# First hand-synchronised Bass kernel for two residual graph layers with layer norm: on-chip FP8 mask, split-precision aggregation, and a second phase that reuses the staging arena

A Trainium2 kernel in raw Bass, reviewed for correctness before it was run.

## The reference

~~~python
import numpy as np
import jax
import jax.numpy as jnp
def _softmax(x, axis=-1):
    return jax.nn.softmax(x, axis=axis)
def _gelu(x):
    return jax.nn.gelu(x, approximate=True)
def _silu(x):
    return jax.nn.silu(x)
def _sigmoid(x):
    return jax.nn.sigmoid(x)
def _layernorm(x, axis=-1, eps=1e-05):
    m = jnp.mean(x, axis=axis, keepdims=True)
    v = jnp.var(x, axis=axis, keepdims=True)
    return (x - m) / jnp.sqrt(v + eps)
def _scatter_add(tgt, idx, src, axis=0):
    return tgt.at[idx].add(src)
def _segment_sum(src, seg, n):
    return jax.ops.segment_sum(src, seg, n)
kernel_name = 'mk_adj_resnorm_d2_adj_r2_5184ae'
def setup_inputs(seed: int=0):
    np.random.seed(seed)
    _w = jnp.asarray
    def _rec_inputs():
        import jax
        import jax.numpy as jnp
        _gk = jax.random.key(seed)
        x = -0.0002928 + 1 * jax.random.normal(jax.random.fold_in(_gk, 1), (4096, 256), jnp.float32)
        _a = jax.random.bernoulli(jax.random.fold_in(_gk, 2), 0.000976562, (4096, 4096))
        adj = _a.astype(jnp.int32)
        return (x, adj)
    x, adj = _rec_inputs()
    def _L0_gnn_setup():
        import jax, jax.numpy as jnp
        import numpy as np
        N = 4096
        D_IN = 256
        D_OUT = 256
        key = jax.random.key(seed)
        k1, k2, k3, k4 = jax.random.split(key, 4)
        node_feats = jax.random.normal(k1, (N, D_IN), dtype=jnp.float32)
        adj_matrix = jax.random.randint(k2, (N, N), 0, 2, dtype=jnp.int32)
        w_self = jax.random.normal(k3, (D_OUT, D_IN), dtype=jnp.float32) * D_IN ** (-0.5)
        w_neigh = jax.random.normal(k4, (D_OUT, D_IN), dtype=jnp.float32) * D_IN ** (-0.5)
        return {'node_feats': node_feats, 'adj_matrix': adj_matrix, 'w_self': w_self, 'w_neigh': w_neigh}
    _L0_gnn_all = _L0_gnn_setup()
    _L0_gnn_in = {k: v for k, v in _L0_gnn_all.items() if k in ('w_self', 'w_neigh')}
    del _L0_gnn_all
    def _L1_gnn_setup():
        import jax, jax.numpy as jnp
        import numpy as np
        N, D_IN, D_OUT = (4096, 256, 256)
        key = jax.random.key(seed)
        ks = jax.random.split(key, 8)
        scale_in = 1.0 / np.sqrt(D_IN)
        scale_cat = 1.0 / np.sqrt(2 * D_OUT)
        return {'x': jax.random.normal(ks[0], (N, D_IN), dtype=jnp.float32), 'adj': jax.random.randint(ks[1], (N, N), 0, 2, dtype=jnp.int32), 'W_self': jax.random.uniform(ks[2], (D_IN, D_OUT), jnp.float32, -scale_in, scale_in), 'b_self': jax.random.uniform(ks[3], (D_OUT,), jnp.float32, -scale_in, scale_in), 'W_nb': jax.random.uniform(ks[4], (D_IN, D_OUT), jnp.float32, -scale_in, scale_in), 'b_nb': jax.random.uniform(ks[5], (D_OUT,), jnp.float32, -scale_in, scale_in), 'W_comb': jax.random.uniform(ks[6], (2 * D_OUT, D_OUT), jnp.float32, -scale_cat, scale_cat), 'b_comb': jax.random.uniform(ks[7], (D_OUT,), jnp.float32, -scale_cat, scale_cat)}
    _L1_gnn_all = _L1_gnn_setup()
    _L1_gnn_in = {k: v for k, v in _L1_gnn_all.items() if k in ('W_self', 'b_self', 'W_nb', 'b_nb', 'W_comb', 'b_comb')}
    del _L1_gnn_all
    return {'x': x, 'adj': adj, 'L0_gnn_w_self': _L0_gnn_in['w_self'], 'L0_gnn_w_neigh': _L0_gnn_in['w_neigh'], 'L1_gnn_W_self': _L1_gnn_in['W_self'], 'L1_gnn_b_self': _L1_gnn_in['b_self'], 'L1_gnn_W_nb': _L1_gnn_in['W_nb'], 'L1_gnn_b_nb': _L1_gnn_in['b_nb'], 'L1_gnn_W_comb': _L1_gnn_in['W_comb'], 'L1_gnn_b_comb': _L1_gnn_in['b_comb']}
def reference(x, adj, L0_gnn_w_self, L0_gnn_w_neigh, L1_gnn_W_self, L1_gnn_b_self, L1_gnn_W_nb, L1_gnn_b_nb, L1_gnn_W_comb, L1_gnn_b_comb):
    import jax
    import jax.numpy as jnp
    def _L0_gnn_ref(node_feats, adj_matrix, w_self, w_neigh):
        import jax, jax.numpy as jnp
        import numpy as np
        N = 4096
        D_IN = 256
        D_OUT = 256
        adj_f = adj_matrix.astype(node_feats.dtype)
        s = adj_f @ node_feats[:, 0]
        has_neigh = jnp.sum(adj_matrix, axis=1) > 0
        s = jnp.where(has_neigh, s, jnp.zeros_like(s))
        neigh_term = s[:, None] * jnp.sum(w_neigh, axis=1)[None, :]
        return jax.nn.relu(node_feats @ w_self.T + neigh_term)
    def _L1_gnn_ref(x, adj, W_self, b_self, W_nb, b_nb, W_comb, b_comb):
        import jax, jax.numpy as jnp
        import numpy as np
        N, D_IN, D_OUT = (4096, 256, 256)
        mask = (adj > 0).astype(x.dtype)
        deg = jnp.sum(mask, axis=1, keepdims=True)
        agg = mask @ x / jnp.maximum(deg, 1.0)
        self_f = x @ W_self + b_self
        nb_f = agg @ W_nb + b_nb
        combined = jnp.concatenate([self_f, nb_f], axis=-1)
        out = combined @ W_comb + b_comb
        return jax.nn.relu(out)
    x = _layernorm(x + _L0_gnn_ref(x, adj, L0_gnn_w_self, L0_gnn_w_neigh), axis=-1)
    x = _layernorm(x + _L1_gnn_ref(x, adj, L1_gnn_W_self, L1_gnn_b_self, L1_gnn_W_nb, L1_gnn_b_nb, L1_gnn_W_comb, L1_gnn_b_comb), axis=-1)
    return x
_drawn_inputs = setup_inputs
def setup_inputs(seed=0):
    import zlib
    import numpy as np
    out = dict(_drawn_inputs(seed))
    spreads = {}
    factors = {'L1_gnn_b_self': 6.279, 'L1_gnn_b_nb': 5.302, 'L1_gnn_b_comb': 3.203}
    for name, (base, spread) in spreads.items():
        noise = np.random.default_rng([zlib.crc32(name.encode()), seed]).standard_normal(out[name].shape)
        drawn = base * np.exp(spread * noise) if base else spread * noise
        out[name] = jnp.asarray(drawn.astype(out[name].dtype))
    for name, factor in factors.items():
        out[name] = (out[name] * factor).astype(out[name].dtype)
    return out
~~~

## The kernel

A first version; none has passed the check yet.

The kernel reads the int32 adjacency once, turns it into an FP8 0/1 mask that stays in SBUF, and runs layer 0 group by group while the mask streams in. The normalised features are scaled by 2^11 and kept as FP16 high and low parts, so the neighbour sums of layer 1 run as FP16 by FP8 matmuls and start before layer 0 has finished. Partial sums are parked in mask bytes that are no longer needed. A second phase adds the self and neighbour terms, normalises, and stores through two alternating output buffers.

~~~python
from contextlib import ExitStack
import concourse.bass as bass
from concourse import mybir
from concourse.alu_op_type import AluOpType as ALU
ACT = mybir.ActivationFunctionType
F32 = mybir.dt.float32
F16 = mybir.dt.float16
BF16 = mybir.dt.bfloat16
FP8 = mybir.dt.float8e4
I32 = mybir.dt.int32
U8 = mybir.dt.uint8
P = 128
N = 4096
D = 256
DH = D // P
IW = 512
GROUPS = N // IW
TPG = IW // P
JT = N // P
CT = 2
CHUNKS = JT // CT
SLOTS = 4
SCALE = 2.0 ** 11
EPS = 1e-5
ONE_FP8 = 56.0
SREP = 32
BN = 6
def build(nc, adjT, xtile, xT, xcol, w0T, wnT, wsT, wbT, wc, bcol, bcomb, ident_d, comb_d, sel_d, out):
    with ExitStack() as ctx:
        def sb(name, shape, dt):
            return ctx.enter_context(nc.sbuf_tensor(name, shape, dt))
        def sem(name):
            return ctx.enter_context(nc.semaphore(name))
        mask = sb("mask", [P, GROUPS * JT * IW], U8)
        mask8 = mask[:, :].bitcast(FP8)
        part32 = mask[:, :].bitcast(F32)
        ROW32 = JT * IW // 4
        x1hl = sb("x1hl", [P, JT * 2 * D], F16)
        ARENA = 8192
        arena = sb("arena", [P, ARENA], F32)
        SLOTW = CT * IW
        stage = [arena[:, k * SLOTW:(k + 1) * SLOTW].bitcast(I32) for k in range(SLOTS)]
        GD = TPG * D
        x0 = arena[:, SLOTS * SLOTW:SLOTS * SLOTW + GD]
        x0T = arena[:, SLOTS * SLOTW + GD:SLOTS * SLOTW + 2 * GD]
        x1s = arena[:, SLOTS * SLOTW + 2 * GD:SLOTS * SLOTW + 3 * GD]
        aggT = [arena[:, k * DH * IW:(k + 1) * DH * IW] for k in range(2)]
        x1f = [arena[:, 2 * GD + k * GD:3 * GD + k * GD] for k in range(2)]
        z = [arena[:, 4 * GD + k * GD:5 * GD + k * GD] for k in range(2)]
        x1T = arena[:, 6 * GD:7 * GD]
        selfb = [arena[:, 7 * GD + k * D:7 * GD + (k + 1) * D] for k in range(2)]
        w0 = sb("w0", [P, DH * D], F32)
        wself = sb("wself", [P, DH * D], F32)
        wnb = sb("wnb", [P, DH * D], F32)
        wnsum = sb("wnsum", [P, D], F32)
        bias3 = sb("bias3", [3, D], BF16)
        ones3 = sb("ones3", [3, P], BF16)
        ident = sb("ident", [P, P], F32)
        comb = sb("comb", [P, 2], F32)
        xs = sb("xs", [P, JT * SREP], BF16)
        xc = sb("xc", [P, JT], F32)
        srow = sb("srow", [P, IW], F32)
        sdeg = sb("sdeg", [P, 2 * TPG], F32)
        scol = sb("scol", [P, TPG], F32)
        dmax = sb("dmax", [P, TPG], F32)
        rdeg = sb("rdeg", [P, JT], F32)
        stats = sb("stats", [P, TPG * BN], F32)
        mv = sb("mv", [P, TPG * 2], F32)
        ve = sb("ve", [P, TPG], F32)
        sd = sb("sd", [P, TPG], F32)
        r0 = sb("r0", [P, TPG], F32)
        rt = sb("rt", [P, TPG], F32)
        rstd = sb("rstd", [P, TPG], F32)
        raw = x1hl[:, 12 * 2 * D:].bitcast(F32)
        wn_r = raw[:, 0:DH * D]
        ws_r = raw[:, DH * D:2 * DH * D]
        wb_r = raw[:, 2 * DH * D:3 * DH * D]
        wc_r = raw[:, 3 * DH * D:5 * DH * D]
        bc_r = raw[:, 5 * DH * D:5 * DH * D + 12]
        ones_r = raw[:, 5 * DH * D + 12:5 * DH * D + 12 + P]
        bcomb_r = raw[0:3, 6 * DH * D:6 * DH * D + D]
        bsum = raw[0:3, 6 * DH * D + D:6 * DH * D + 2 * D]
        brem = raw[0:3, 7 * DH * D:7 * DH * D + D]
        bacc = raw[0:3, 7 * DH * D + D:7 * DH * D + 2 * D]
        sel = raw[0:3, 8 * DH * D:8 * DH * D + 3]
        bpart = x1hl[0:3, 10 * 2 * D:10 * 2 * D + D].bitcast(BF16)
        xrem = raw[:, 9 * DH * D:9 * DH * D + JT]
        def ps(name, banks):
            return ctx.enter_context(nc.psum_tensor(name, [P, banks * 512], F32))
        acc0 = ps("acc0", 2)
        work = ps("work", 2)
        fin = ps("fin", 2)
        psS = ps("psS", 1)
        psX = ps("psX", 1)
        names = """const_in b_in raw_in adj0 adj1 adj2 adj3 x0_in x0T_in ones_set xs_ready
            wprod_ready wprod_taken bias_ready mask_ready l0_ready s_ready srow_ready comb_ready
            comb_taken scol_ready guard_in rdeg_ready pre_ready u_ready st_ready mv_ready ve_ready sd_ready
            r_steps rstd_ready x1s_ready hi_ready lo_ready sum_ready part_ready acc0_ready
            x1f_ready xt_ready x1T_ready agg_ready sum2_ready fin_ready selfb_ready v_ready z_ready st2_ready
            mv2_ready ve2_ready sd2_ready r2_steps rstd2_ready out_ready out_done prep dmax_ready""".split()
        S = {n: sem(n) for n in names}
        adj_in = [S["adj%d" % k] for k in range(SLOTS)]
        block = ctx.enter_context(nc.Block())
        @block.sync
        def _(sp):
            def load(chunk, slot):
                sp.dma_start(stage[slot], adjT[bass.ds(chunk, 1), :, :].rearrange("c p n -> p (c n)")
                             ).then_inc(adj_in[slot], 16)
            for s in range(SLOTS):
                load(s, s)
            with sp.Fori(1, GROUPS * CHUNKS // SLOTS) as m:
                for s in range(SLOTS):
                    sp.wait_ge(S["mask_ready"], m * SLOTS + (s + 1 - SLOTS))
                    load(m * SLOTS + s, s)
            for n, g in enumerate(FINAL_ORDER):
                sp.wait_ge(S["out_ready"], TPG * (n + 1))
                sp.dma_start(out[g], z[n % 2]).then_inc(S["out_done"], 16)
            sp.wait_ge(S["out_done"], 16 * GROUPS)
        @block.gpsimd
        def _(pool):
            pool.dma_start(x0T, xT[0]).then_inc(S["x0T_in"], 16)
            pool.dma_start(x0, xtile[0]).then_inc(S["x0_in"], 16)
            with pool.Fori(1, GROUPS) as g:
                pool.wait_ge(S["l0_ready"], g)
                pool.dma_start(x0T, xT[bass.ds(g, 1)].rearrange("c p n -> p (c n)")).then_inc(S["x0T_in"], 16)
                pool.wait_ge(S["x1s_ready"], TPG * g)
                pool.dma_start(x0, xtile[bass.ds(g, 1)].rearrange("c p n -> p (c n)")).then_inc(S["x0_in"], 16)
            for n, g in enumerate(FINAL_ORDER):
                if n == 0:
                    pool.wait_ge(S["lo_ready"], JT)
                if n >= 2:
                    pool.wait_ge(S["z_ready"], TPG * (n - 1))
                    pool.wait_ge(S["xt_ready"], 2 * (n - 1))
                for k in range(TPG):
                    o = (g * TPG + k) * 2 * D
                    nc.gpsimd.tensor_tensor(x1f[n % 2][:, k * D:(k + 1) * D], x1hl[:, o:o + D],
                                            x1hl[:, o + D:o + 2 * D], ALU.add).then_inc(S["x1f_ready"], 1)
        @block.scalar
        def _(act):
            act.dma_start(xc[:, :], xcol).then_inc(S["const_in"], 16)
            act.dma_start(w0[:, :], w0T).then_inc(S["const_in"], 16)
            act.dma_start(ident[:, :], ident_d).then_inc(S["const_in"], 16)
            act.dma_start(comb[:, :], comb_d).then_inc(S["const_in"], 16)
            act.dma_start(wn_r, wnT).then_inc(S["raw_in"], 16)
            act.dma_start(ws_r, wsT).then_inc(S["raw_in"], 16)
            act.dma_start(wb_r, wbT).then_inc(S["raw_in"], 16)
            act.dma_start(wc_r, wc).then_inc(S["raw_in"], 16)
            act.dma_start(bc_r, bcol).then_inc(S["raw_in"], 16)
            act.dma_start(bcomb_r, bcomb).then_inc(S["b_in"], 16)
            act.dma_start(sel, sel_d).then_inc(S["b_in"], 16)
            act.wait_ge(S["wprod_ready"], 1)
            nc.scalar.copy(wnsum[:, :], acc0[:, 0:D]).then_inc(S["wprod_taken"], 1)
            act.wait_ge(S["wprod_ready"], 2)
            nc.scalar.copy(wself[:, :], work[:, 0:DH * D]).then_inc(S["wprod_taken"], 1)
            act.wait_ge(S["wprod_ready"], 3)
            nc.scalar.copy(wnb[:, :], work[:, 512:512 + DH * D]).then_inc(S["wprod_taken"], 1)
            def partial(g):
                act.wait_ge(S["sum_ready"], g)
                nc.scalar.copy(part32[:, bass.ds(g * ROW32, DH * IW)], work[:, :]).then_inc(S["part_ready"], 1)
            def layer0(g):
                act.wait_ge(S["s_ready"], g + 1)
                nc.scalar.copy(srow[:, :], psS[:, :]).then_inc(S["srow_ready"], 1)
                act.wait_ge(S["ve_ready"], g + 1)
                nc.scalar.activation(sd[:, :], ve[:, :], ACT.Sqrt).then_inc(S["sd_ready"], 1)
                for k in range(TPG):
                    act.wait_ge(S["x1s_ready"], g * TPG + k + 1)
                    nc.scalar.copy(x1hl[:, bass.ds((g * TPG + k) * 2 * D, D)],
                                   x1s[:, k * D:(k + 1) * D]).then_inc(S["hi_ready"], 1)
            layer0(0)
            layer0(1)
            with act.Fori(2, GROUPS) as g:
                partial(g - 1)
                layer0(g)
            def transposed(n):
                for h in range(2):
                    act.wait_ge(S["xt_ready"], 2 * n + h + 1)
                    if n >= 1 and h == 0:
                        act.wait_ge(S["fin_ready"], TPG * n)
                    if n == 0 and h == 0:
                        act.wait_ge(S["lo_ready"], JT)
                    bank = psS if h == 0 else psX
                    nc.scalar.copy(x1T[:, h * 512:(h + 1) * 512], bank[:, :]).then_inc(S["x1T_ready"], 1)
            def self_parts(n):
                for k in range(TPG):
                    t = n * TPG + k
                    act.wait_ge(S["fin_ready"], t + 1)
                    if t >= 2:
                        act.wait_ge(S["v_ready"], t - 1)
                    nc.scalar.copy(selfb[t % 2], fin[:, (t % 2) * 512 + D:(t % 2) * 512 + 2 * D]
                                   ).then_inc(S["selfb_ready"], 1)
                act.wait_ge(S["ve2_ready"], n + 1)
                nc.scalar.activation(sd[:, :], ve[:, :], ACT.Sqrt).then_inc(S["sd2_ready"], 1)
            for n in range(GROUPS):
                transposed(n)
                self_parts(n)
        @block.vector
        def _(dve):
            nc.vector.memset(xs[:, :], 0.0).then_inc(S["prep"], 1)
            nc.vector.memset(ones3[:, :], 1.0).then_inc(S["ones_set"], 1)
            nc.vector.memset(ones_r, 1.0).then_inc(S["ones_set"], 1)
            xsv = xs[:, :].rearrange("p (j c) -> p c j", c=SREP)
            dve.wait_ge(S["const_in"], 64)
            dve.wait_ge(S["prep"], 1)
            nc.vector.tensor_copy(xsv[:, 0, :], xc[:, :]).then_inc(S["prep"], 1)
            dve.wait_ge(S["prep"], 2)
            nc.vector.tensor_tensor(xc[:, :], xc[:, :], xsv[:, 0, :], ALU.subtract).then_inc(S["prep"], 1)
            dve.wait_ge(S["prep"], 3)
            nc.vector.tensor_copy(xsv[:, 1, :], xc[:, :]).then_inc(S["prep"], 1)
            dve.wait_ge(S["prep"], 4)
            nc.vector.tensor_tensor(xc[:, :], xc[:, :], xsv[:, 1, :], ALU.subtract).then_inc(S["prep"], 1)
            dve.wait_ge(S["prep"], 5)
            nc.vector.tensor_copy(xsv[:, 2, :], xc[:, :]).then_inc(S["xs_ready"], 1)
            nc.vector.memset(xsv[:, 3, :], 1.0).then_inc(S["xs_ready"], 1)
            dve.wait_ge(S["b_in"], 32)
            dve.wait_ge(S["wprod_ready"], 4)
            nc.vector.tensor_tensor(bsum, psX[0:3, 0:D], bcomb_r, ALU.add).then_inc(S["prep"], 1)
            dve.wait_ge(S["prep"], 6)
            nc.vector.tensor_scalar(brem, bsum, SCALE, None, ALU.mult).then_inc(S["prep"], 1)
            dve.wait_ge(S["prep"], 7)
            nc.vector.tensor_copy(bpart, brem).then_inc(S["prep"], 1)
            dve.wait_ge(S["prep"], 8)
            nc.vector.tensor_scalar(bacc, bpart, sel[:, 0:1], None, ALU.mult).then_inc(S["prep"], 1)
            for m in range(1, 3):
                dve.wait_ge(S["prep"], 4 * m + 5)
                nc.vector.tensor_tensor(brem, brem, bpart, ALU.subtract).then_inc(S["prep"], 1)
                dve.wait_ge(S["prep"], 4 * m + 6)
                nc.vector.tensor_copy(bpart, brem).then_inc(S["prep"], 1)
                dve.wait_ge(S["prep"], 4 * m + 7)
                nc.vector.scalar_tensor_tensor(out=bacc, in0=bpart, scalar=sel[:, m:m + 1], in1=bacc,
                                               op0=ALU.mult, op1=ALU.add).then_inc(S["prep"], 1)
                dve.wait_ge(S["prep"], 4 * m + 8)
                nc.vector.tensor_copy(bias3[:, :], bacc).then_inc(S["prep"], 1)
            dve.wait_ge(S["prep"], 17)
            def to_mask(g, c):
                slot = c % SLOTS
                dve.wait_ge(adj_in[slot], g * (16 * CHUNKS // SLOTS) + 16 * (c // SLOTS + 1))
                nc.vector.tensor_scalar(mask[:, bass.ds(g * (JT * IW) + c * CT * IW, CT * IW)], stage[slot],
                                        0.0, ONE_FP8, ALU.is_gt, ALU.mult).then_inc(S["mask_ready"], 1)
            def degrees(g):
                dve.wait_ge(S["comb_ready"], g + 1)
                nc.vector.tensor_copy(sdeg[:, :], psX[:, 0:2 * TPG]).then_inc(S["comb_taken"], 1)
                dve.wait_ge(S["comb_taken"], g + 1)
                sv = sdeg[:, :].rearrange("p (k c) -> p c k", c=2)
                nc.vector.scalar_tensor_tensor(out=scol[:, :], in0=sv[:, 1, :], scalar=0.0, in1=sv[:, 0, :],
                                               op0=ALU.is_gt, op1=ALU.mult).then_inc(S["scol_ready"], 1)
                nc.vector.tensor_scalar(dmax[:, :], sv[:, 1, :], 1.0, None, ALU.max).then_inc(S["dmax_ready"], 1)
            def pre_act(g, k):
                if k == 0:
                    dve.wait_ge(S["l0_ready"], g + 1)
                    dve.wait_ge(S["scol_ready"], g + 1)
                nc.vector.scalar_tensor_tensor(out=x1s[:, k * D:(k + 1) * D], in0=wnsum[:, :],
                                               scalar=scol[:, k:k + 1], in1=fin[:, k * D:(k + 1) * D],
                                               op0=ALU.mult, op1=ALU.add).then_inc(S["pre_ready"], 1)
            def residual(g, k):
                if k == 0:
                    dve.wait_ge(S["x0_in"], g * 16 + 16)
                dve.wait_ge(S["pre_ready"], g * TPG + k + 1)
                nc.vector.scalar_tensor_tensor(out=x0[:, k * D:(k + 1) * D], in0=x1s[:, k * D:(k + 1) * D],
                                               scalar=0.0, in1=x0[:, k * D:(k + 1) * D],
                                               op0=ALU.max, op1=ALU.add).then_inc(S["u_ready"], 1)
            def moments(src, k, value, count, done, last):
                dve.wait_ge(value, count)
                nc.vector.bn_stats(stats[:, k * BN:(k + 1) * BN], src).then_inc(done, 1)
                dve.wait_ge(done, count)
                nc.vector.bn_aggr(mv[:, 2 * k:2 * k + 2], stats[:, k * BN:(k + 1) * BN]).then_inc(last, 1)
            mean = mv[:, :].rearrange("p (k c) -> p c k", c=2)[:, 0, :]
            var = mv[:, :].rearrange("p (k c) -> p c k", c=2)[:, 1, :]
            def inv_std(g, gain, eps, mv_s, ve_s, sd_s, steps, done):
                dve.wait_ge(mv_s, g * TPG + TPG)
                nc.vector.tensor_scalar(ve[:, :], var, eps, None, ALU.add).then_inc(ve_s, 1)
                dve.wait_ge(sd_s, g + 1)
                nc.vector.reciprocal(r0[:, :], sd[:, :]).then_inc(steps, 1)
                dve.wait_ge(steps, g * 4 + 1)
                nc.vector.tensor_tensor(rt[:, :], r0[:, :], r0[:, :], ALU.mult).then_inc(steps, 1)
                dve.wait_ge(steps, g * 4 + 2)
                nc.vector.tensor_tensor(rt[:, :], rt[:, :], ve[:, :], ALU.mult).then_inc(steps, 1)
                dve.wait_ge(steps, g * 4 + 3)
                nc.vector.tensor_scalar(rt[:, :], rt[:, :], -0.5, 1.5, ALU.mult, ALU.add).then_inc(steps, 1)
                dve.wait_ge(steps, g * 4 + 4)
                nc.vector.scalar_tensor_tensor(out=rstd[:, :], in0=r0[:, :], scalar=gain, in1=rt[:, :],
                                               op0=ALU.mult, op1=ALU.mult).then_inc(done, 1)
            def layer0_norm(g):
                inv_std(g, SCALE, EPS, S["mv_ready"], S["ve_ready"], S["sd_ready"], S["r_steps"],
                        S["rstd_ready"])
                dve.wait_ge(S["dmax_ready"], g + 1)
                nc.vector.reciprocal(rdeg[:, bass.ds(g * TPG, TPG)], dmax[:, :]).then_inc(S["rdeg_ready"], 1)
                dve.wait_ge(S["rstd_ready"], g + 1)
                for k in range(TPG):
                    nc.vector.tensor_scalar(x1s[:, k * D:(k + 1) * D], x0[:, k * D:(k + 1) * D],
                                            mv[:, 2 * k:2 * k + 1], rstd[:, k:k + 1], ALU.subtract, ALU.mult
                                            ).then_inc(S["x1s_ready"], 1)
                for k in range(TPG):
                    dve.wait_ge(S["hi_ready"], g * TPG + k + 1)
                    o = (g * TPG + k) * 2 * D
                    nc.vector.tensor_tensor(x1hl[:, bass.ds(o + D, D)], x1s[:, k * D:(k + 1) * D],
                                            x1hl[:, bass.ds(o, D)], ALU.subtract).then_inc(S["lo_ready"], 1)
            dve.wait_ge(S["wprod_taken"], 1)
            with dve.Fori(0, GROUPS) as g:
                for c in range(CHUNKS):
                    to_mask(g, c)
                degrees(g)
                for k in range(TPG):
                    pre_act(g, k)
                for k in range(TPG):
                    residual(g, k)
                for k in range(TPG):
                    moments(x0[:, k * D:(k + 1) * D], k, S["u_ready"], g * TPG + k + 1, S["st_ready"],
                            S["mv_ready"])
                layer0_norm(g)
            def gather(n, g):
                if n >= 2:
                    dve.wait_ge(S["fin_ready"], TPG * (n - 1))
                if g == GROUPS - 1:
                    dve.wait_ge(S["sum_ready"], g)
                    dve.wait_ge(S["lo_ready"], JT)
                    nc.vector.tensor_copy(aggT[n % 2], work[:, :]).then_inc(S["agg_ready"], 1)
                elif g == 0:
                    dve.wait_ge(S["acc0_ready"], 1)
                    nc.vector.tensor_copy(aggT[n % 2], acc0[:, :]).then_inc(S["agg_ready"], 1)
                else:
                    dve.wait_ge(S["sum2_ready"], g)
                    dve.wait_ge(S["part_ready"], g)
                    bank = work if g % 2 else acc0
                    nc.vector.tensor_tensor(aggT[n % 2], bank[:, :], part32[:, g * ROW32:g * ROW32 + DH * IW],
                                            ALU.add).then_inc(S["agg_ready"], 1)
            def layer1(n, g):
                zn = z[n % 2]
                if n >= 2:
                    dve.wait_ge(S["out_done"], 16 * (n - 1))
                for k in range(TPG):
                    t = n * TPG + k
                    dve.wait_ge(S["selfb_ready"], t + 1)
                    if t == 0:
                        dve.wait_ge(S["rdeg_ready"], GROUPS)
                    nc.vector.scalar_tensor_tensor(
                        out=zn[:, k * D:(k + 1) * D], in0=fin[:, (t % 2) * 512:(t % 2) * 512 + D],
                        scalar=rdeg[:, g * TPG + k:g * TPG + k + 1], in1=selfb[t % 2],
                        op0=ALU.mult, op1=ALU.add).then_inc(S["v_ready"], 1)
                    dve.wait_ge(S["v_ready"], t + 1)
                    dve.wait_ge(S["x1f_ready"], t + 1)
                    nc.vector.scalar_tensor_tensor(
                        out=zn[:, k * D:(k + 1) * D], in0=zn[:, k * D:(k + 1) * D], scalar=0.0,
                        in1=x1f[n % 2][:, k * D:(k + 1) * D], op0=ALU.max, op1=ALU.add
                    ).then_inc(S["z_ready"], 1)
                for k in range(TPG):
                    moments(zn[:, k * D:(k + 1) * D], k, S["z_ready"], n * TPG + k + 1, S["st2_ready"],
                            S["mv2_ready"])
            def layer1_norm(n):
                zn = z[n % 2]
                inv_std(n, 1.0, EPS * SCALE * SCALE, S["mv2_ready"], S["ve2_ready"], S["sd2_ready"],
                        S["r2_steps"], S["rstd2_ready"])
                dve.wait_ge(S["rstd2_ready"], n + 1)
                for k in range(TPG):
                    nc.vector.tensor_scalar(zn[:, k * D:(k + 1) * D], zn[:, k * D:(k + 1) * D],
                                            mv[:, 2 * k:2 * k + 1], rstd[:, k:k + 1], ALU.subtract, ALU.mult
                                            ).then_inc(S["out_ready"], 1)
            gather(0, FINAL_ORDER[0])
            gather(1, FINAL_ORDER[1])
            for n, g in enumerate(FINAL_ORDER):
                layer1(n, g)
                layer1_norm(n)
                if n + 2 < GROUPS:
                    gather(n + 2, FINAL_ORDER[n + 2])
        @block.tensor
        def _(pe):
            mm = nc.tensor.matmul
            def fold(dst, lhs, rhs0):
                for h in range(DH):
                    for m in range(DH):
                        last = mm(dst[:, h * D:(h + 1) * D], lhs[:, m * D + h * P:m * D + (h + 1) * P],
                                  wc_r[:, (rhs0 + m) * D:(rhs0 + m + 1) * D], start=(m == 0), stop=(m == DH - 1))
                last.then_inc(S["wprod_ready"], 1)
            pe.wait_ge(S["ones_set"], 2)
            pe.wait_ge(S["raw_in"], 80)
            for m in range(DH):
                last = mm(acc0[:, 0:D], ones_r, wn_r[:, m * D:(m + 1) * D], start=(m == 0), stop=(m == DH - 1))
            last.then_inc(S["wprod_ready"], 1)
            fold(work[:, 0:512], ws_r, 0)
            fold(work[:, 512:1024], wb_r, DH)
            for m in range(2 * DH):
                last = mm(psX[0:3, 0:D], bc_r[:, 3 * m:3 * m + 3], wc_r[:, m * D:(m + 1) * D],
                          start=(m == 0), stop=(m == 2 * DH - 1))
            last.then_inc(S["wprod_ready"], 1)
            def layer0_products(g):
                pe.wait_ge(S["x0T_in"], 16 * (g + 1))
                if g == 0:
                    pe.wait_ge(S["const_in"], 64)
                else:
                    pe.wait_ge(S["pre_ready"], TPG * g)
                for k in range(TPG):
                    for h in range(DH):
                        last = mm(fin[:, k * D:(k + 1) * D], x0T[:, h * IW + k * P:h * IW + (k + 1) * P],
                                  w0[:, h * D:(h + 1) * D], start=(h == 0), stop=(h == DH - 1))
                last.then_inc(S["l0_ready"], 1)
            def neighbour_sums(g):
                if g == 0:
                    pe.wait_ge(S["xs_ready"], 2)
                else:
                    pe.wait_ge(S["srow_ready"], g)
                for j in range(JT):
                    if j % CT == 0:
                        pe.wait_ge(S["mask_ready"], g * CHUNKS + j // CT + 1)
                    q = j % 4 * SREP
                    last = mm(psS[q:q + SREP, :], xs[:, j * SREP:(j + 1) * SREP],
                              mask8[:, (g * JT + j) * IW:(g * JT + j + 1) * IW],
                              start=(j < 4), stop=(j >= JT - 4), tile_position=(0, q))
                last.then_inc(S["s_ready"], 1)
            def columns(g):
                pe.wait_ge(S["srow_ready"], g + 1)
                if g == 0:
                    pe.wait_ge(S["prep"], 6)
                else:
                    pe.wait_ge(S["comb_taken"], g)
                for k in range(TPG):
                    last = mm(psX[:, 2 * k:2 * k + 2], srow[:, k * P:(k + 1) * P], comb[:, :],
                              start=True, stop=True)
                last.then_inc(S["comb_ready"], 1)
            def aggregate(dst, g, j, start, stop):
                for part in range(2):
                    for h in range(DH):
                        o = (j * 2 + part) * D + h * P
                        last = mm(dst[:, h * IW:(h + 1) * IW], x1hl[:, o:o + P],
                                  mask8[:, (g * JT + j) * IW:(g * JT + j + 1) * IW],
                                  start=(start and part == 0), stop=(stop and part == 1))
                return last
            for g in range(GROUPS):
                layer0_products(g)
                neighbour_sums(g)
                if g == 0:
                    columns(0)
                    pe.wait_ge(S["wprod_taken"], 3)
                else:
                    if g >= 2:
                        pe.wait_ge(S["part_ready"], g - 1)
                    for j in range(TPG * g):
                        if j == TPG // 2:
                            columns(g)
                        aggregate(work, g, j, j == 0, False)
                    for k in range(TPG):
                        pe.wait_ge(S["lo_ready"], TPG * g + k + 1)
                        last = aggregate(work, g, TPG * g + k, False, k == TPG - 1)
                    last.then_inc(S["sum_ready"], 1)
                for k in range(TPG):
                    pe.wait_ge(S["lo_ready"], TPG * g + k + 1)
                    j = TPG * g + k
                    last = aggregate(acc0, 0, j, j == 0, j == JT - 1)
            last.then_inc(S["acc0_ready"], 1)
            def turn_x1(n):
                for h in range(2):
                    bank = psS if h == 0 else psX
                    if n >= 1:
                        pe.wait_ge(S["x1T_ready"], 2 * (n - 1) + h + 1)
                    elif h == 1:
                        pe.wait_ge(S["comb_taken"], GROUPS)
                    pe.wait_ge(S["x1f_ready"], TPG * n + 2 * h + 2)
                    for q in range(4):
                        k, f = 2 * h + q // 2, q % 2
                        last = nc.tensor.transpose(bank[:, q * P:(q + 1) * P],
                                                   x1f[n % 2][:, k * D + f * P:k * D + (f + 1) * P], ident[:, :])
                    last.then_inc(S["xt_ready"], 1)
            def layer1_products(n):
                pe.wait_ge(S["agg_ready"], n + 1)
                if n == 0:
                    pe.wait_ge(S["prep"], 17)
                    pe.wait_ge(S["ones_set"], 2)
                for k in range(TPG):
                    t = n * TPG + k
                    b = (t % 2) * 512
                    if t >= 2:
                        pe.wait_ge(S["v_ready"], t - 1)
                    else:
                        pe.wait_ge(S["pre_ready"], TPG * GROUPS)
                    for h in range(DH):
                        mm(fin[:, b:b + D], aggT[n % 2][:, h * IW + k * P:h * IW + (k + 1) * P],
                           wnb[:, h * D:(h + 1) * D], start=(h == 0), stop=(h == DH - 1))
                    mm(fin[:, b + D:b + 2 * D], ones3[:, :], bias3[:, :], start=True, stop=False)
                    if k % 2 == 0:
                        pe.wait_ge(S["x1T_ready"], 2 * n + k // 2 + 1)
                    for h in range(DH):
                        last = mm(fin[:, b + D:b + 2 * D], x1T[:, (2 * k + h) * P:(2 * k + h + 1) * P],
                                  wself[:, h * D:(h + 1) * D], start=False, stop=(h == DH - 1))
                    last.then_inc(S["fin_ready"], 1)
            turn_x1(0)
            layer1_products(0)
            for g in range(1, GROUPS - 1):
                turn_x1(g)
                pe.wait_ge(S["agg_ready"], g)
                for j in range(TPG * (g + 1), JT):
                    last = aggregate(work if g % 2 else acc0, g, j, j == TPG * (g + 1), j == JT - 1)
                last.then_inc(S["sum2_ready"], 1)
                layer1_products(g)
            turn_x1(GROUPS - 1)
            layer1_products(GROUPS - 1)
FINAL_ORDER = [GROUPS - 1] + list(range(GROUPS - 1))
def kernel(**inputs):
    import numpy as _np
    import concourse.bacc as _bacc
    from concourse import mybir as _mybir
    from concourse.bass_utils import run_bass_kernel_spmd as _run
    a = {k: _np.asarray(v) for k, v in inputs.items()}
    x = a["x"]
    rows = lambda w, t: w.reshape(t, P, -1).transpose(1, 0, 2).reshape(P, -1)
    bias = _np.concatenate([a["L1_gnn_b_self"], a["L1_gnn_b_nb"]]).reshape(2 * DH, P)
    comb = _np.zeros((P, 2), _np.float32)
    for q in range(4):
        comb[q * SREP:q * SREP + 3, 0] = 1.0
        comb[q * SREP + 3, 1] = 1.0
    arrays = {
        "adjT": a["adj"].reshape(GROUPS, IW, CHUNKS, CT, P).transpose(0, 2, 4, 3, 1)
                        .reshape(GROUPS * CHUNKS, P, CT * IW),
        "xtile": x.reshape(GROUPS, TPG, P, D).transpose(0, 2, 1, 3).reshape(GROUPS, P, TPG * D),
        "xT": x.T.reshape(DH, P, GROUPS, IW).transpose(2, 1, 0, 3).reshape(GROUPS, P, DH * IW),
        "xcol": x[:, 0].reshape(JT, P).T,
        "w0T": rows(a["L0_gnn_w_self"].T, DH),
        "wnT": rows(a["L0_gnn_w_neigh"].T, DH),
        "wsT": rows(a["L1_gnn_W_self"].T, DH),
        "wbT": rows(a["L1_gnn_W_nb"].T, DH),
        "wc": rows(a["L1_gnn_W_comb"], 2 * DH),
        "bcol": _np.repeat(bias.T, 3, axis=1),
        "bcomb": _np.broadcast_to(a["L1_gnn_b_comb"], (3, D)),
        "ident": _np.eye(P, dtype=_np.float32),
        "comb": comb,
        "sel": _np.eye(3, dtype=_np.float32),
    }
    arrays = {k + "_dram": _np.ascontiguousarray(v) for k, v in arrays.items()}
    nc = _bacc.Bacc("TRN2", target_bir_lowering=False, num_devices=1)
    args = [nc.dram_tensor(k, v.shape, _mybir.dt.from_np(v.dtype), kind="ExternalInput").ap()
            for k, v in arrays.items()]
    out = nc.dram_tensor("out_dram", (GROUPS, P, TPG * D), F32, kind="ExternalOutput").ap()
    build(nc, *args, out)
    r = _run(nc, [arrays], core_ids=[0]).results[0]["out_dram"]
    return r.reshape(GROUPS, P, TPG, D).transpose(0, 2, 1, 3).reshape(N, D)
~~~

## The check

The check is the build for the chip, then a run in the instruction-level simulator with its race detector on. The run must end, and the outputs must be finite and agree with the reference within bounds. The ways it can end:

A. it passes
B. a data race: two accesses to the same memory (SBUF, PSUM or DRAM) that nothing orders, a PSUM bank conflict among them
C. a semaphore race: a wait that different increments can meet, or an increment or clear that is not ordered with a wait and can change what the wait sees
D. deadlock or hang: instructions wait on each other for ever, whether the build finds the cycle, the simulator stops, or the run times out
E. NaN or inf turns up in an output or on the way
F. wrong values: finite, but they differ from the reference by more than the check allows
G. a read of memory that was never written or still holds another tile's data, or an access out of bounds
H. the build refuses the kernel: no space, an operand or instruction that the hardware rules do not allow, or a check of the builder such as low-precision accumulation
I. the chip stops the program with an error

## The review, before the run

**Space.** `mask` 128 KiB, `x1hl` 32 KiB, `arena` 32 KiB and about 13 KiB of small tensors come to about 205 KiB of the roughly 208 usable. PSUM uses exactly eight banks.

**Prologue.** `prep` counts to 9 before the bias loop and 17 after it, and every wait matches. `wprod_ready` reaches 4, `raw_in` 80, `const_in` 64 and `b_in` 32; each DMA wait asks for the full total. The raw weights lie in `x1hl` tiles 12 and up and `bpart` in tile 10. Both are consumed before DVE enters its loop, so before ACT writes those tiles.

**Adjacency.** There is one semaphore per stage slot. A reload waits for `mask_ready` ≥ 4(m-1)+s+1, and DVE waits for 64g+16(c//4+1). Only one transfer per semaphore is ever in flight. `x0T_in` and `x0_in` are safe too: the next load waits for `l0_ready` or `x1s_ready`, which imply that the previous load was awaited.

**PSUM.**
- `psS` is guarded by `srow_ready`, `psX` by `prep` 6 and then `comb_taken`, and `fin` by `pre_ready` and later `v_ready`. `v_ready` also covers ACT's read, through `selfb_ready`.
- `work` is guarded by `part_ready`, and `acc0` by `wprod_taken` 3.
- In phase two, `agg_ready` ≥ g frees the bank pair that group g reuses.
- The four column tiles of `psS` start in separate quadrants. The bias matmul's `start=True` clears bits only over a finished neighbour product.

**Parked partials.** `part32` row g covers j = 0..7 of group g. Phase two reads j ≥ 4(g+1), which is at least 8 for g ≥ 1, so no live mask is lost.

**Arena reuse.** `aggT` and `x1f` lie over the stage slots, `z` over `x0` and `x0T`, and `x1T` over `x1s`. The `lo_ready` JT wait and the PE chain order these. Refilling `x1f` waits for `z_ready` 4(n-1) and `xt_ready` 2(n-1), as it must.

**Progress.** ACT runs `partial(g-1)` before `layer0(g)`, while PE needs `part_ready` g-1 before `columns(g)`; no cycle. `gather(n+2)` needs `fin_ready` 4(n+1) and `sum2_ready` n+1, which PE reaches without it.

**Numerics.** 0x38 is 1.0 in FP8 e4m3. The three BF16 parts of x[:,0] keep about 24 bits. The scaled norm output is at most about 32,700, inside FP16 range. `EPS * SCALE * SCALE` matches the scaled second norm. The transposes and the folded weights index correctly.

**Least trust: `out_done`.** SP issues `sp.dma_start(out[g], z[n % 2]).then_inc(S["out_done"], 16)` and waits only for `out_ready` before the next store. DVE guards reuse of `z` with `dve.wait_ge(S["out_done"], 16 * (n - 1))`.

Take n = 2. Store 0 reads `z[0]` and store 1 reads `z[1]`. Store 1 is released by `out_ready` 8, and nothing in `layer1(1)` or on SP waits for store 0 to complete. Both may be in flight when DVE asks for 16. That count can be met by store 0 alone, by store 1 alone, or by a mixture, and DVE then overwrites `z[0]`. The same holds at each later n: at n = 3, stores 1 and 2 both feed the wait for 32.

The Trainium skill's DMA page says that completion is not FIFO per issuing engine, and that two transfers in flight on one semaphore can satisfy the earlier wait too soon. It asks for one semaphore per in-flight slot. The adjacency loads obey this; the stores do not. Simulated timing will probably finish store 0 first, so values should be right, but an ordering check should object. A detector that treats one queue as FIFO would let it pass.

Smaller doubts are FP16 or BF16 against FP8 operands, and register-valued waits inside `Fori`.

Chances: A 0.33, B 0.07, C 0.48, D 0.03, E 0.01, F 0.03, G 0.01, H 0.04, I 0.00.

Forecast: C

## The result

The version failed with a semaphore race.

~~~text
SemaphoreRace: DVE (I-837) waits for semaphore $153 out_done >= 16, which can be met by SP (I-102) (incremented it to 16) and also by SP (I-104) (incremented it to 32): on hardware the wait may pass after either.
~~~

## The repair

A later version passed the same check. Against the failing version:

~~~diff
--- before.py
+++ after.py
@@ -97,9 +97,10 @@
             comb_taken scol_ready guard_in rdeg_ready pre_ready u_ready st_ready mv_ready ve_ready sd_ready
             r_steps rstd_ready x1s_ready hi_ready lo_ready sum_ready part_ready acc0_ready
             x1f_ready xt_ready x1T_ready agg_ready sum2_ready fin_ready selfb_ready v_ready z_ready st2_ready
-            mv2_ready ve2_ready sd2_ready r2_steps rstd2_ready out_ready out_done prep dmax_ready""".split()
+            mv2_ready ve2_ready sd2_ready r2_steps rstd2_ready out_ready out_done0 out_done1 prep dmax_ready""".split()
         S = {n: sem(n) for n in names}
         adj_in = [S["adj%d" % k] for k in range(SLOTS)]
+        out_done = [S["out_done%d" % k] for k in range(2)]
         block = ctx.enter_context(nc.Block())
         @block.sync
         def _(sp):
@@ -114,17 +115,11 @@
                     load(m * SLOTS + s, s)
             for n, g in enumerate(FINAL_ORDER):
                 sp.wait_ge(S["out_ready"], TPG * (n + 1))
-                sp.dma_start(out[g], z[n % 2]).then_inc(S["out_done"], 16)
-            sp.wait_ge(S["out_done"], 16 * GROUPS)
+                sp.dma_start(out[g], z[n % 2]).then_inc(out_done[n % 2], 16)
+            for b in range(2):
+                sp.wait_ge(out_done[b], 16 * (GROUPS // 2))
         @block.gpsimd
         def _(pool):
-            pool.dma_start(x0T, xT[0]).then_inc(S["x0T_in"], 16)
-            pool.dma_start(x0, xtile[0]).then_inc(S["x0_in"], 16)
-            with pool.Fori(1, GROUPS) as g:
-                pool.wait_ge(S["l0_ready"], g)
-                pool.dma_start(x0T, xT[bass.ds(g, 1)].rearrange("c p n -> p (c n)")).then_inc(S["x0T_in"], 16)
-                pool.wait_ge(S["x1s_ready"], TPG * g)
-                pool.dma_start(x0, xtile[bass.ds(g, 1)].rearrange("c p n -> p (c n)")).then_inc(S["x0_in"], 16)
             for n, g in enumerate(FINAL_ORDER):
                 if n == 0:
                     pool.wait_ge(S["lo_ready"], JT)
@@ -137,6 +132,8 @@
                                             x1hl[:, o + D:o + 2 * D], ALU.add).then_inc(S["x1f_ready"], 1)
         @block.scalar
         def _(act):
+            act.dma_start(x0T, xT[0]).then_inc(S["x0T_in"], 16)
+            act.dma_start(x0, xtile[0]).then_inc(S["x0_in"], 16)
             act.dma_start(xc[:, :], xcol).then_inc(S["const_in"], 16)
             act.dma_start(w0[:, :], w0T).then_inc(S["const_in"], 16)
             act.dma_start(ident[:, :], ident_d).then_inc(S["const_in"], 16)
@@ -166,11 +163,23 @@
                     act.wait_ge(S["x1s_ready"], g * TPG + k + 1)
                     nc.scalar.copy(x1hl[:, bass.ds((g * TPG + k) * 2 * D, D)],
                                    x1s[:, k * D:(k + 1) * D]).then_inc(S["hi_ready"], 1)
+            def next_x(g):
+                act.wait_ge(S["l0_ready"], g + 1)
+                act.dma_start(x0T, xT[bass.ds(g + 1, 1)].rearrange("c p n -> p (c n)")
+                              ).then_inc(S["x0T_in"], 16)
+                act.wait_ge(S["x1s_ready"], TPG * g + TPG)
+                act.dma_start(x0, xtile[bass.ds(g + 1, 1)].rearrange("c p n -> p (c n)")
+                              ).then_inc(S["x0_in"], 16)
             layer0(0)
+            next_x(0)
             layer0(1)
-            with act.Fori(2, GROUPS) as g:
+            next_x(1)
+            with act.Fori(2, GROUPS - 1) as g:
                 partial(g - 1)
                 layer0(g)
+                next_x(g)
+            partial(GROUPS - 2)
+            layer0(GROUPS - 1)
             def transposed(n):
                 for h in range(2):
                     act.wait_ge(S["xt_ready"], 2 * n + h + 1)
@@ -258,12 +267,12 @@
                 nc.vector.scalar_tensor_tensor(out=x0[:, k * D:(k + 1) * D], in0=x1s[:, k * D:(k + 1) * D],
                                                scalar=0.0, in1=x0[:, k * D:(k + 1) * D],
                                                op0=ALU.max, op1=ALU.add).then_inc(S["u_ready"], 1)
-            def moments(src, k, value, count, done, last):
+            def halves(src, k, value, count, done):
                 dve.wait_ge(value, count)
                 nc.vector.bn_stats(stats[:, k * BN:(k + 1) * BN], src).then_inc(done, 1)
-                dve.wait_ge(done, count)
-                nc.vector.bn_aggr(mv[:, 2 * k:2 * k + 2], stats[:, k * BN:(k + 1) * BN]).then_inc(last, 1)
-            mean = mv[:, :].rearrange("p (k c) -> p c k", c=2)[:, 0, :]
+            def moments(last):
+                for k in range(TPG):
+                    nc.vector.bn_aggr(mv[:, 2 * k:2 * k + 2], stats[:, k * BN:(k + 1) * BN]).then_inc(last, 1)
             var = mv[:, :].rearrange("p (k c) -> p c k", c=2)[:, 1, :]
             def inv_std(g, gain, eps, mv_s, ve_s, sd_s, steps, done):
                 dve.wait_ge(mv_s, g * TPG + TPG)
@@ -282,8 +291,6 @@
             def layer0_norm(g):
                 inv_std(g, SCALE, EPS, S["mv_ready"], S["ve_ready"], S["sd_ready"], S["r_steps"],
                         S["rstd_ready"])
-                dve.wait_ge(S["dmax_ready"], g + 1)
-                nc.vector.reciprocal(rdeg[:, bass.ds(g * TPG, TPG)], dmax[:, :]).then_inc(S["rdeg_ready"], 1)
                 dve.wait_ge(S["rstd_ready"], g + 1)
                 for k in range(TPG):
                     nc.vector.tensor_scalar(x1s[:, k * D:(k + 1) * D], x0[:, k * D:(k + 1) * D],
@@ -304,8 +311,11 @@
                 for k in range(TPG):
                     residual(g, k)
                 for k in range(TPG):
-                    moments(x0[:, k * D:(k + 1) * D], k, S["u_ready"], g * TPG + k + 1, S["st_ready"],
-                            S["mv_ready"])
+                    halves(x0[:, k * D:(k + 1) * D], k, S["u_ready"], g * TPG + k + 1, S["st_ready"])
+                dve.wait_ge(S["dmax_ready"], g + 1)
+                dve.wait_ge(S["st_ready"], g * TPG + TPG)
+                nc.vector.reciprocal(rdeg[:, bass.ds(g * TPG, TPG)], dmax[:, :]).then_inc(S["rdeg_ready"], 1)
+                moments(S["mv_ready"])
                 layer0_norm(g)
             def gather(n, g):
                 if n >= 2:
@@ -326,7 +336,7 @@
             def layer1(n, g):
                 zn = z[n % 2]
                 if n >= 2:
-                    dve.wait_ge(S["out_done"], 16 * (n - 1))
+                    dve.wait_ge(out_done[n % 2], 16 * (n // 2))
                 for k in range(TPG):
                     t = n * TPG + k
                     dve.wait_ge(S["selfb_ready"], t + 1)
@@ -343,8 +353,9 @@
                         in1=x1f[n % 2][:, k * D:(k + 1) * D], op0=ALU.max, op1=ALU.add
                     ).then_inc(S["z_ready"], 1)
                 for k in range(TPG):
-                    moments(zn[:, k * D:(k + 1) * D], k, S["z_ready"], n * TPG + k + 1, S["st2_ready"],
-                            S["mv2_ready"])
+                    halves(zn[:, k * D:(k + 1) * D], k, S["z_ready"], n * TPG + k + 1, S["st2_ready"])
+                dve.wait_ge(S["st2_ready"], n * TPG + TPG)
+                moments(S["mv2_ready"])
             def layer1_norm(n):
                 zn = z[n % 2]
                 inv_std(n, 1.0, EPS * SCALE * SCALE, S["mv2_ready"], S["ve2_ready"], S["sd2_ready"],
~~~

## Which parts matter

Each of these was run through the same check:

- only the part of the repair at lines 169 to 174 (from `layer0(0)`) of the failing version: failed with a data race ("RaceCondition: Single-core race (core 0) / WRITE(arena) without proper synchronization with prior op WRITE(arena) that updates x0T_in to 32, but this WRITE only waited on x0T_in >= 16. Both are SDMA packets (numbered per (queue, engine) ring, over the whole run, in the order their producers registered them): prior is packets on SWDGE queue 0 (qPoolDynamic) engines 0,1,2,3,4,5,6,7,8,9,10,11,12,13,14,15 (#2 on engine 0); current is packets on HWDGE queue of Activation (qActDynamicHW) engines 0,1,2,3,4,5,6,7,8,9,10,11,12,13,14,15 (#11 on engine 0): differen")
- the repair without its part at lines 169 to 174 (from `layer0(0)`) of the failing version: deadlocked ("DeadlockException: Deadlock detected! / simulate(): machine quiescent with 22 timeline(s) still parked — deadlock: /   core 0 I-122: parked on SemWait { wait: SyncWait { sync_type: semaphore, id: 133, ant_name: Some("lo_ready"), wait_mode: sem_ge_imm, wait_value: Some(32), wait_reg: None }, receive_overhead_ns: 35 }")

## Why

The fault is one completion semaphore shared by two output stores that can be in flight together.

SP issues `sp.dma_start(out[g], z[n % 2]).then_inc(S["out_done"], 16)` for every n. Before each store it waits only for `out_ready`. DVE protects the reuse of a `z` buffer with `dve.wait_ge(S["out_done"], 16 * (n - 1))`, entered from n = 2.

That wait asks for 16 only at n = 2. In DVE's code order, `layer1_norm(0)` brings `out_ready` to 4 and releases store 0 from `z[0]`. `layer1_norm(1)` brings it to 8 and releases store 1 from `z[1]`. `layer1(2)` then waits for 16 and writes `z[0]`.

No wait between these points asks for store 0 to be complete. When DVE reaches the wait, 32 increments may already be on their way, and 16 of them are enough. The tool states this: the wait for 16 can be met by the increment to 16 and also by the one to 32. SP issues its stores in order, so the two increments belong to stores 0 and 1. Each later n has the same shape; at n = 3, stores 1 and 2 both feed the wait for 32.

The lines that remove the fault are these:
- `out_done0 out_done1` in the name list, and the list `out_done` built from them;
- `.then_inc(out_done[n % 2], 16)`;
- `dve.wait_ge(out_done[n % 2], 16 * (n // 2))`;
- the two closing waits for `16 * (GROUPS // 2)`, which is 64 for four stores each.

This is a cure. At `layer1(n)` the stores already issued on `out_done[n % 2]` are n-2, n-4 and so on, n // 2 of them. The wait asks for all of their increments. The next store on that semaphore is store n, which needs `out_ready` 4(n+1), and that comes from `layer1_norm(n)`, after the wait. No other increment can stand in.

The rest of the repair has nothing to do with the message. It moves the `x0` and `x0T` loads from Pool to ACT, splits `moments` into `halves` and `moments`, moves the `rdeg` reciprocal and drops the unused `mean`. The failing run had the Pool loads and still reached the second output store, after all of layer 0.

The two partial runs show only that the parts of the load move depend on each other:
- With `next_x` added and Pool's loop kept, both engines load `xT[1]` into `x0T` once `l0_ready` reaches 1. The tool reports ACT's write as ordered only after `x0T_in` 16, while the other write raises it to 32.
- With Pool's loop gone and no `next_x`, only the first load remains. In PE's order, `layer0_products(1)` comes before `neighbour_sums(1)` and `columns(1)`. It waits for `x0T_in` 32, which no remaining load supplies. In DVE's order, `degrees(1)` comes before `layer0_norm(1)`, so DVE waits for PE's second `comb_ready`. `lo_ready` therefore stays at 4, and the parked wait for 32 never ends. The message does not name that waiter's engine.

No run isolates the `out_done` lines. The first partial run lacked them but failed on another fault; the second had them but deadlocked. The failing version with only those lines changed was not run. That it would pass is an inference from the code and from the later version passing; no run shows it.

## On a chip

It could do harm: the Trainium skill's DMA page says that two transfers in flight on one semaphore can satisfy an earlier wait before the first has landed, and that only the full count from a transfer's own engines means it is done. Some engines could have posted for both stores while another had not finished its share of store 0; DVE would then overwrite `z[0]`, and rows of `out[7]` could be wrong. Store 1 is issued a whole group's work after store 0, so this would probably be rare; no chip run is shown.

## The review in hindsight

The review named the semaphore, the two lines and the trip, and chose the letter that came. The deciding step was "nothing in `layer1(1)` or on SP waits for store 0 to complete". It turned a familiar double-buffer count into a question of how many stores could be outstanding at the wait. Comparing the stores with the adjacency loads, which have one semaphore per slot, confirmed it.

One detail is loose: "by store 0 alone, by store 1 alone, or by a mixture". Both stores cover 128 partitions and so use all 16 engines. The DMA page says that each engine's increment lands after that engine's earlier writes. Sixteen increments from store 1 would therefore imply that store 0's data had landed. The harmful case is the mixture, in which some engines have counted twice and another not at all.

The chance kept for a pass rested on a checker that might treat one queue as FIFO. The run shows that this checker did not do so for these two stores.

## What to carry to other kernels

For every wait on a DMA semaphore, count the increments that may be issued before the wait passes, those issued while it is pending included. If that count exceeds the number asked for, a later transfer can stand in for an earlier one unless something else orders the two, even when one engine issues both. Give each buffer of a double-buffered store its own completion semaphore, and check that the next store on it is released only after the wait. When loads move from one engine to another, remove the old issue and add the new one together: adding the new loads with the old ones kept gave a data race here, and the repair without the new loads in the loop gave a deadlock.
